# A change to a kernel

A Trainium2 kernel in raw Bass. Each change is traced through the code before it is run; then its result is given, and at the end why.

## The inputs

From the reference program:

~~~python
kernel_name = 'mk_xattn_ffn_d4_seqx_r8_631e70'
~~~

The reference program's inputs, by name, type and shape:

~~~text
x: float32 [64, 64, 128]
ctx_1024: float32 [64, 64, 128]
mask_Bx1xSxS2_ff0: float32 [64, 1, 64, 64]
L0_xattn_wq: float32 [128, 128]
L0_xattn_bq: float32 [128]
L0_xattn_wk: float32 [128, 128]
L0_xattn_bk: float32 [128]
L0_xattn_wv: float32 [128, 128]
L0_xattn_bv: float32 [128]
L0_xattn_wo: float32 [128, 128]
L0_xattn_bo: float32 [128]
L0_xattn_time_decay: float32 []
L0_ffn_router_w: float32 [8, 128]
L0_ffn_w1: float32 [8, 128, 512]
L0_ffn_w2: float32 [8, 512, 128]
L1_ffn_gate_w: float32 [8, 128]
L1_ffn_gate_b: float32 [8]
L1_ffn_W1: float32 [8, 128, 512]
L1_ffn_b1: float32 [8, 512]
L1_ffn_W2: float32 [8, 512, 128]
L1_ffn_b2: float32 [8, 128]
L2_xattn_wq: float32 [128, 16, 8]
L2_xattn_wk: float32 [128, 16, 8]
L2_xattn_wv: float32 [128, 16, 8]
L2_xattn_wo: float32 [16, 8, 128]
L2_ffn_weight: float32 [128, 128]
L2_ffn_bias: float32 [128]
L3_xattn_W_qa: float32 [8, 128, 128]
L3_xattn_b_qa: float32 [8, 128]
L3_xattn_W_ka: float32 [8, 128, 128]
L3_xattn_b_ka: float32 [8, 128]
L3_xattn_W_va: float32 [8, 128, 128]
L3_xattn_b_va: float32 [8, 128]
L3_xattn_W_qt: float32 [8, 128, 128]
L3_xattn_b_qt: float32 [8, 128]
L3_xattn_W_kt: float32 [8, 128, 128]
L3_xattn_b_kt: float32 [8, 128]
L3_xattn_W_vt: float32 [8, 128, 128]
L3_xattn_b_vt: float32 [8, 128]
L3_xattn_W_o: float32 [8, 128, 128]
L3_xattn_b_o: float32 [8, 128]
L3_xattn_W_ffn: float32 [8, 128, 128]
L3_xattn_b_ffn: float32 [8, 128]
L3_xattn_gamma: float32 [8, 128]
L3_xattn_beta: float32 [8, 128]
L3_xattn_gating_factor: float32 [8]
L3_ffn_scale: float32 [128]
L3_ffn_centroids: float32 [8, 128]
L3_ffn_up_w: float32 [8, 128, 512]
L3_ffn_down_w: float32 [8, 256, 128]
~~~

## The kernel

This version passes the check below. Parts that the changes do not touch are left out, as marked.

~~~python
from contextlib import ExitStack
import concourse.bass as bass
from concourse import mybir
ALU = mybir.AluOpType
ACT = mybir.ActivationFunctionType
F32 = mybir.dt.float32
AX_X = mybir.AxisListType.X
NT = 32
NP = 16
SMALL = 2.0 ** -40
NBK = 8
NEG = -1000000000.0
MAGIC = 12582912.0
RW = 128
HALF = 14
PARTS = ((0, HALF), (HALF, NT))
SLOTS = [2 * (b - a) + 7 for a, b in PARTS]
NS = sum(SLOTS)
GROUPS = [(c, min(4, end - c)) for start, end in ((0, SLOTS[0]), (SLOTS[0], NS)) for c in range(start, end, 4)]
GA = -(-SLOTS[0] // 4)
NGF = len(GROUPS)
GROUP_OF = {c + j: g for g, (c, n) in enumerate(GROUPS) for j in range(n)}
PARTS1 = ((0, 16), (16, 24), (24, NT))
# ... lines 24 to 29 stand in the diff
SLOTS3 = [b - a + 7 for a, b in PARTS3]
NS3 = sum(SLOTS3)
GROUPS3 = [(c, min(4, end - c)) for start, end in ((0, SLOTS3[0]), (SLOTS3[0], NS3)) for c in range(start, end, 4)]
GA3 = -(-SLOTS3[0] // 4)
NG3 = len(GROUPS3)
NO3 = 8
GROUP3_OF = {c + j: g for g, (c, n) in enumerate(GROUPS3) for j in range(n)}
SQ = ["L0q", "L0k", "L0v", "L0o", "L2q", "L2k", "L2v", "L2o", "q0", "q0r", "q1", "q1r", "k0", "k0r", "k1", "k1r",
      "va", "vt", "o3", "ffn3"]
COL = ["bq0", "bk0", "q0", "q0r", "q1", "q1r", "k0", "k0r", "k1", "k1r", "gamma", "beta", "gf", "td", "bv0c"]
ROW = ["bv0", "bo0", "bv3", "bo3", "bffn3", "b2ffn", "scale3"]
SM = ["r0", "r1", "c3", "gb", "revi", "nh"]
CST = {"ident": 128, "ones": 128, "tri": 128, "cos": 128, "sin": 128, "dist": 64, "causal": 64, "km8": 4, "km16": 2, "jm": 4, "DS": 128, "DG": 1, "e1": 16, "chunk": 48, "places": 112}
SMALLS = ["dist", "causal", "km8", "km16", "jm", "DG", "e1"]
WIDES = ["ones", "tri", "cos", "sin", "DS", "chunk", "places"]
class Sig:
    def __init__(self, sem, by, counts):
        self.sem, self.by, self.up = sem, by, (sem, by)
        self.first, total = {}, 0
        for stage, n in counts.items():
            self.first[stage] = total
            total += n
    def at(self, stage, i):
        return self.by * (self.first[stage] + i + 1)
class Eng:
    def __init__(self, e, own):
        self.e, self.own, self.n, self.met, self.prev = e, own, 0, {}, None
    def wait_ge(self, sig, stage, i):
        if i >= 0 and self.met.get(sig.sem.name, 0) < sig.at(stage, i):
            self.met[sig.sem.name] = sig.at(stage, i)
            self.e.wait_ge(sig.sem, sig.at(stage, i))
    def after(self, n):
        if self.met.get(self.own.name, 0) < n:
            self.met[self.own.name] = n
            self.e.wait_ge(self.own, n)
    def tick(self, ins):
        ins.then_inc(self.own, 1)
        self.n += 1
        return self.n
    def alone(self):
        if self.prev and self.met.get(self.prev[0].name, 0) < self.prev[1]:
            self.met[self.prev[0].name] = self.prev[1]
            self.e.wait_ge(*self.prev)
    def raises(self, ins, sig, stage, i):
        ins.then_inc(*sig.up)
        self.prev = (sig.sem, sig.at(stage, i))
    def step(self, f, *a, **k):
        self.after(self.n)
        return self.tick(f(*a, **k))
def build(nc, x, ctx_in, mask, wsq, rows, consts, wq2, w1a, w2a, w1b, w2b, b1, b2, upw, dnw, out):
    with ExitStack() as es:
        def sb(name, shape, dt=F32):
            return es.enter_context(nc.sbuf_tensor(name, shape, dt))
        def psum(name, n):
            return es.enter_context(nc.psum_tensor(name, [128, n], F32))
        def sig(name, by=1, **counts):
            return Sig(es.enter_context(nc.semaphore(name)), by, counts)
        V, S, G, T = nc.vector, nc.scalar, nc.gpsimd, nc.tensor
# ... lines 88 to 107 left out
        big2 = sb("big2", [128, 4096])
# ... lines 109 to 152 left out
        xnb = [big2[:, 2048 + 256 * i:2304 + 256 * i] for i in range(6)]
        xxn = [big2[:, 3584 + 256 * i:3840 + 256 * i] for i in range(2)]
        xV = [Vall[:, 544 * i:544 * i + 544] for i in range(3)]
        qv = [uni[:, 8192 + 512 * i:8704 + 512 * i] for i in range(6)]
        su = [uni[:, 8192 + 128 * i:8320 + 128 * i] for i in range(9)]
        am = [sb(f"am{i}", [128, 64]) for i in range(2)]
        gt = sb("gt", [128, NT, 2])
        lgS = sb("lgS", [128, 8 * NT])
        xT1 = [sb(f"xT1_{i}", [128, 128]) for i in range(2)]
        fm = [sb(f"fm{i}", [128, 18]) for i in range(4)]
        rt = sb("rt", [128, 3400])
        rts = sb("rts", [128, 64])
        trash = sb("trash", [128, 64])
        gaps, gaps1 = sb("gaps", [128, NT]), sb("gaps1", [128, NT])
        etF = [sb(f"etF{i}", [128, 48], mybir.dt.int32) for i in range(2)]
        carry = sb("carry", [128, 16])
        nx = sb("nx", [128, NT])
        ids = sb("ids", [128, NT])
        tabI = sb("tabI", [128, 24], mybir.dt.uint32)
        still = sb("still", [128, 256])
        SP = {}
        SP["F0"] = (nc.dram_tensor("F0_xbuf", (128 * NS + 8192, RW), F32).ap(), nc.dram_tensor("F0_ybuf", (128 * NS + 128, 128), F32).ap())
        SP["F1"] = (nc.dram_tensor("F1_xbuf", (8192 + 16 * RANGE, RW), F32).ap(), nc.dram_tensor("F1_ybuf", (128 + 16 * RANGE, 128), F32).ap())
        rows_of_tokens = nc.dram_tensor("F1_rows", (128 * NT, 128), F32).ap()
        SP["F3"] = (nc.dram_tensor("F3_xbuf", (128 * NS3, RW3), F32).ap(),)
        idxT = sb("idxT", [128, NG3, 4], mybir.dt.uint32)
        idxS = sb("idxS", [128, NT, 2], mybir.dt.uint32)
        idxG = sb("idxG", [128, NT, 2], mybir.dt.uint32)
        mvb = [sb(f"mvb{i}", [128, 16]) for i in range(8)]
        gb = [gb2[:, 128 * i:128 * i + 128] for i in range(8)]
        b2r = sb("b2r", [128, 8, 128])
        b0, b1p, b2p = psum("b0", 512), psum("b1", 512), psum("b2", 512)
        bS = psum("bS", 1024)
        bP = psum("bP", 1024)
        b7 = psum("b7", 512)
        HB = [b2p[:, :], bS[:, 0:512], bS[:, 512:1024], b7[:, :]]
        YB = [bP[:, 0:512], bP[:, 512:1024]]
        ident, ones, tri = K["ident"], K["ones"], K["tri"]
        def centred(t):
            return bP[:, 0:128] if t % 2 and t >= NT - 6 else b7[:, 288:416]
        def w_(n):
            return W[:, SQ.index(n), :]
        def col(n):
            i = COL.index(n)
            return C[:, i:i + 1]
        def row(n):
            return R[:, ROW.index(n), :]
        def sm(n):
            return M[:, SM.index(n), :]
        xv = x.rearrange("b s d -> (b s) d").rearrange("(t p) d -> p t d", p=128)
        cv = ctx_in.rearrange("b s d -> (b s) d").rearrange("(t p) d -> p t d", p=128)
        ov = out.rearrange("b s d -> (b s) d").rearrange("(t p) d -> p t d", p=128)
        cvk = ctx_in.rearrange("b s d -> (b s) d").rearrange("(n k) d -> k n d", k=64)
        mv_ = mask.rearrange("b o q k -> (b o q) k").rearrange("(t p) k -> p t k", p=128)
        cin = big2[:, :].rearrange("p (t d) -> p t d", t=NT)
        W1 = big1[:, :].rearrange("p (e f) -> p e f", e=8)
        W2 = big2[:, :].rearrange("p (e c d) -> p e c d", e=8, c=4)
        W2n = big2[:, 0:2048].rearrange("p (e c d) -> p e c d", e=8, c=2)
        ld_id, ld_wq, ld_small = (sig(n, 16, su=1) for n in ("ld_id", "ld_wq", "ld_small"))
# ... lines 212 to 218 stand in the diff
        ld_v = [sig(f"ld_v{i}", 16, A1=8) for i in range(4)]
        zeroed = sig("zeroed", 16, su=5)
        scat = [sig(f"scat{h}", 16, F0=2 * (b - a), F1=(0, NT)[h], F3=PARTS3[h][1] - PARTS3[h][0]) for h, (a, b) in enumerate(PARTS)]
        fetched = [sig(f"fetched{i}", 16, F0=NGF // 4, F1=2, F3=NG3 // 4) for i in range(4)]
        stored = [sig(f"stored{i}", 16, F0=NGF // 2, F1=8) for i in range(2)]
        gathered = [sig(f"gathered{i}", 16, F0=8, F1=3 + EARLY // 8 + (8 if i % 4 >= 2 else (NT - EARLY) // 4),
                       F3=sum(n for _, n in GROUPS3[i::NO3])) for i in range(NO3)]
        sent = gathered
        f_c0 = sig("f_c0", F1=EARLY)
        s_eo, s_exp, s_zero = sig("s_eo", su=1), sig("s_exp", su=1), sig("s_zero", su=2)
        s_tr, s_cc, s_bv, s_bo = sig("s_tr", su=8), sig("s_cc", su=8), sig("s_bv", su=1), sig("s_bo", su=1)
        s_in, s_sums, s_wc = sig("s_in", su=1), sig("s_sums", su=1), sig("s_wc", su=1)
        tl = {L: NT for L in ("A0", "A1", "A2", "A3")}
        pr = {L: NP for L in ("A0", "A1", "A2", "A3")}
        b_vi = sig("b_vi", A0=3)
        b_cb = sig("b_cb", A1=NP, A2=NP)
        b_ve, b_rs = sig("b_ve", **pr), sig("b_rs", **pr)
        b_xn = sig("b_xn", A0=NP, A1=NP, A3=NP)
        b_T, b_Tc, b_On = (sig(n, **pr) for n in ("b_T", "b_Tc", "b_On"))
        b_V, b_nm = sig("b_V", A0=NP, A2=NP, A3=NP), sig("b_nm", A1=NP)
        b_Kx, b_Vc, b_xr = (sig(n, A0=NP, A1=NP, A2=NP) for n in ("b_Kx", "b_Vc", "b_xr"))
        b_QK, b_Qc = sig("b_QK", A0=NP, A2=NP), sig("b_Qc", A0=NP, A2=NP)
        b_OT, b_Oc, b_Y = (sig(n, A0=NP, A2=NP, A3=NP) for n in ("b_OT", "b_Oc", "b_Y"))
        b_xb = sig("b_xb", A0=NP)
        b_SC, b_Se, b_ex = (sig(n, **tl) for n in ("b_SC", "b_Se", "b_ex"))
        b_mx, b_sb = (sig(n, A0=NT, A1=NT, A2=NT) for n in ("b_mx", "b_sb"))
        b_Pa, b_Pb, b_Pc, b_Pd, b_AV = (sig(n, **tl) for n in ("b_Pa", "b_Pb", "b_Pc", "b_Pd", "b_AV"))
        c_vi = sig("c_vi", A3=3)
        c_xb, c_ks, c_qs, c_Vt, c_Vc, c_y, c_ve2, c_rs2, c_N, c_Nc, c_Z, c_xz = (
            sig(n, A3=NP) for n in ("c_xb", "c_ks", "c_qs", "c_Vt", "c_Vc", "c_y", "c_ve2", "c_rs2", "c_N", "c_Nc", "c_Z", "c_xz"))
        c_K, c_rk, c_Q, c_rq, c_Kx = (sig(n, A3=2 * NP) for n in ("c_K", "c_rk", "c_Q", "c_rq", "c_Kx"))
        m_ve, m_rs = (sig(n, F2=NBK) for n in ("m_ve", "m_rs"))
        f_xn, f_xT, f_xc = (sig(n, F2=NBK) for n in ("f_xn", "f_xT", "f_xc"))
        f_ls, f_le = sig("f_ls", F0=1, F1=1), sig("f_le", F0=1, F1=1)
        f_oh, f_rk = sig("f_oh", F0=2, F1=6, F3=2), sig("f_rk", F0=2, F1=4, F3=2)
        f_rc = sig("f_rc", F0=2, F1=3, F3=2)
        f_wc = sig("f_wc", F0=NS)
        t_ve, t_rs, t_nm, t_xn, t_lc = (sig(n, F0=NP, F1=NP, F3=NP) for n in ("t_ve", "t_rs", "t_nm", "t_xn", "t_lc"))
        t_xT, t_xc, t_lg = (sig(n, F0=NT, F1=NT, F3=NT) for n in ("t_xT", "t_xc", "t_lg"))
        f_is, f_gt = sig("f_is", F0=2, F1=3, F3=2), sig("f_gt", F0=2, F1=4)
        f_et, f_ec = sig("f_et", F0=NGF, F1=16, F3=NG3), sig("f_ec", F0=NGF, F1=16, F3=NG3)
        f_up = sig("f_up", F0=NS, F1=64, F3=NS3)
        f_hA, f_hV = sig("f_hA", F0=NS, F1=32, F3=NS3), sig("f_hV", F1=32, F3=NS3)
        f_dn, f_yo = sig("f_dn", F0=NS, F1=16, F3=NS3), sig("f_yo", F0=NGF, F1=16, F3=NG3)
        q_nm, q_z, q_ab, q_out, q_Y, q_xr = (sig(n, F2=NBK) for n in ("q_nm", "q_z", "q_ab", "q_out", "q_Y", "q_xr"))
        n_fx, n_xs, n_nx = (sig(n, F3=NP) for n in ("n_fx", "n_xs", "n_nx"))
        n_tab, n_ht, n_hcA, n_hcV = sig("n_tab", F0=2, F3=2), sig("n_ht", F3=NS3), sig("n_hcA", F3=NS3 // 2), sig("n_hcV", F3=NS3 - NS3 // 2)
        own = {n: es.enter_context(nc.semaphore(n + "_own")) for n in ("sp", "pool", "act", "dve", "pe")}
        KINDS = {"A0": 0, "A1": 1, "A2": 2, "A3": 3}
        NEXT = {"A0": "F0", "A1": "F1", "A2": "F2", "A3": "F3"}
        def sp_setup(q):
            q.e.dma_start(ident[:, :], consts["ident"]).then_inc(*ld_id.up)
            q.e.dma_start(wdT[:, :], wq2).then_inc(*ld_wq.up)
            q.e.dma_start(cin[:, 0:8, :], cv[:, 0:8, :]).then_inc(*ld_ctx[0].up)
            q.e.dma_start(k_small[:, :], consts["small"]).then_inc(*ld_small.up)
            q.e.dma_start(W[:, 0:4, :], wsq[:, 0:4, :]).then_inc(*ld_wa.up)
            q.e.dma_start(X[:, 0:8, :], xv[:, 0:8, :]).then_inc(*ld_x[0].up)
            q.e.dma_start(R[:, :, :], rows).then_inc(*ld_rows.up)
# ... lines 277 to 303 left out
            q.e.dma_start(ring,
                          SP[L][0][128 * c:128 * (c + n), :].rearrange("(c p) d -> p c d", p=128)).then_inc(*fetched[i % 4].up)
        def sp_store(q, L, i, c, n):
            o = uni[:, 9216 + 512 * (i % 2):][:, 0:128 * n]
            q.wait_ge(f_yo, L, i)
            q.e.dma_start(SP[L][1][128 * (c + 1):128 * (c + 1 + n), :].rearrange("(c p) d -> p c d", p=128),
                          o.rearrange("p (c d) -> p c d", c=n)).then_inc(*stored[i % 2].up)
        def sp_rows(q, L):
            for w in range(NP):
                q.wait_ge(t_xn, L, w)
                q.e.dma_start(rows_of_tokens[256 * w:256 * w + 256, :].rearrange("(i p) d -> p i d", p=128),
                              XA[:, 2 * w:2 * w + 2, :]).then_inc(*laid.up)
        def sp_sparse(q, L):
            def fetch(i):
                q.wait_ge(scat[1], L, NT - 1)
                q.wait_ge(f_et, L, i - 4)
                q.e.dma_start(ring1(i), SP[L][0][8192 + RANGE * i:8192 + RANGE * (i + 1), :].rearrange("(p c) d -> p c d", c=3)
                              ).then_inc(*fetched[i % 4].up)
            for i in range(16):
                if 8 <= i + 3 < 16:
                    fetch(i + 3)
                to = SP[L][1][128 + RANGE * i:128 + RANGE * (i + 1), :]
                q.wait_ge(f_yo, L, i)
                q.e.dma_start(to.rearrange("(c p) d -> p c d", c=3) if i < 8 else to.rearrange("(p c) d -> p c d", c=3),
                              rows1(i)).then_inc(*stored[i % 2].up)
        def sp_choices(q, L):
            def fetch(g):
                q.wait_ge(scat[int(g >= GA)], L, 2 * (PARTS[g >= GA][1] - PARTS[g >= GA][0]) - 1)
                sp_fetch(q, L, g, *GROUPS[g])
            for g in range(3):
                fetch(g)
            for g in range(NGF):
                if g + 3 < NGF:
                    fetch(g + 3)
                sp_store(q, L, g, *GROUPS[g])
        def sp_nearest(q, L):
            def fetch(g):
                h = int(g >= GA3)
                q.wait_ge(scat[h], L, PARTS3[h][1] - PARTS3[h][0] - 1)
                sp_fetch(q, L, g, *GROUPS3[g])
            q.wait_ge(b_AV, "A3", NT - 1)
            for g in range(NG3):
                fetch(g)
            for i in range(NO3):
                q.wait_ge(sent[i], L, sum(n for _, n in GROUPS3[i::NO3]) - 1)
        def sp_program(e):
            q = Eng(e, own["sp"])
            sp_setup(q)
            q.wait_ge(s_wc, "su", 0)
            q.wait_ge(s_cc, "su", 7)
            sp_weights(q, "F0", w1a, w2a, W2)
            for v in range(4):
                sp_values(q, v)
            sp_choices(q, "F0")
            sp_weights(q, "F1", w1b, w2b, W2)
            for v in range(4, NP):
                sp_values(q, v)
            q.e.dma_start(B1[:, :, :], b1).then_inc(*ld_bias.up)
# ... lines 362 to 368 stand in the diff
        EARLY1 = {29: (0, 3), 30: (3, 6), 31: (6, 9), 33: (9, 10), 35: (10, 12)}
        LATE1 = {2: (24, 26), 3: (26, 28), 4: (28, 29), 5: (29, 30), 6: (30, 31), 7: (31, 32)}
        AHEAD0 = {26: (0, 1), 27: (1, 3)}
        EARLY0 = {27: (3, 6), 28: (6, 9), 29: (9, 12), 30: (12, 15), 32: (15, 20), 34: (20, 23), 36: (23, 2 * HALF)}
        EARLY3 = {29: (0, 5), 30: (5, 8), 31: (8, 10), 32: (10, 12), 33: (12, 14), 34: (14, 15), 35: (15, HALF3)}
        SLOWER1 = {33: 3, 36: 3, 37: 5}
        TABLED1 = {34: (0, 1), 37: (1, 2), 40: (2, 10)}
        NORMED, SIZES = {16: 0, 18: 1, 27: 2, 30: 3, 35: 4}, {22: 0, 26: 1, 32: 2}
        LATER = {0: (2, 3), 1: (4, 5, 6, 7)}
        def values_of(v):
            return uni[:, 10240 + 512 * (v % 4):10752 + 512 * (v % 4)].rearrange("p (n d) -> p n d", n=4)
        def choices_of(F, t):
            return (1,) if F == "F1" and t < EARLY else (0, 1)
        def fetch_of(F, v, c):
            if F == "F0":
                return v // 2
            return 3 + EARLY // 8 + (v // 2 if c else (v - EARLY // 2) // 2)
        def ring1(i):
            return uni[0:PARTN, 9728 + 512 * (i % 4):10112 + 512 * (i % 4)].rearrange("p (c d) -> p c d", c=3)
        def rows1(i):
            return uni[0:PARTN, 7168 + 512 * (i % 2):7552 + 512 * (i % 2)].rearrange("p (c d) -> p c d", c=3)
        def ring_of(L, i, n):
            wide = RW3 if L == "F3" else RW
            return uni[:, 4 * wide * (i % 4):][:, 0:wide * n].rearrange("p (c d) -> p c d", c=n)
        def turned3(g):
            return uni[:, 4112 + 512 * (g % 2):4624 + 512 * (g % 2)]
        def hidden3(c):
            return (uni[:, base + 256 * (c % 3):base + 256 + 256 * (c % 3)] for base in (5136, 5904, 6672))
        def results3(g):
            n = GROUPS3[g][1]
            return uni[:, 7440 + 512 * (g % NO3):][:, 0:128 * n].rearrange("p (c d) -> p c d", c=n)
        def hT_of(c):
            return uni[:, 5120 + 512 * (c % 3):][:, 0:512], uni[:, 6656 + 512 * (c % 3):][:, 0:512]
        def steps_of(B):
            i, j = B % 3, B % 2
            return rt[:, 512 * i:512 * i + 512], uni[:, 8192 + 512 * j:8704 + 512 * j], uni[:, 9216 + 512 * i:9728 + 512 * i]
        def product_of(B):
            return b7[:, :] if B % 2 else bP[:, 512:1024]
        def turned_of(B):
            return rt[:, 2276 + 512 * (B % 2):2788 + 512 * (B % 2)]
        def xT_of(g):
            return uni[:, 8192 + 512 * (g % 2):][:, 0:512]
        def part_of(c):
            return int(c >= SLOTS[0])
        def ranks1_at(h):
            n = 16 * (PARTS1[h][1] - PARTS1[h][0])
            return b1p[:, 0:n], b1p[:, n:2 * n], n
        def place1(t):
            at = 8192 + PARTN * t if t < PARTS1[0][1] else PARTN * (t - PARTS1[0][1])
            return uni[:, at:at + PARTN]
        def places1(h):
            t0, t1 = PARTS1[h]
            at = 8192 if h == 0 else PARTN * (t0 - PARTS1[0][1])
            return uni[:, at:at + PARTN * (t1 - t0)].rearrange("p (t n) -> p t n", n=PARTN)
        def expert1(t):
            return rt[:, 2628 + 24 * t:2652 + 24 * t]
        def part3_of(c):
            return int(c >= SLOTS3[0])
# ... lines 427 to 468 left out
        def pe_choices(p, L):
# ... lines 470 to 483 left out
            def down(c):
# ... lines 485 to 488 left out
                for j in range(4):
                    ins = T.matmul(YB[g % 2][:, 128 * k_:128 * k_ + 128], hT_of(c)[0][:, 128 * j:128 * j + 128],
                                   big2[:, bass.ds(expert[c] * 512 + 128 * j, 128)], start=j == 0, stop=j == 3)
# ... lines 492 to 511 left out
        def pe_pairs(p, L, after):
            kind, F = KINDS[L], NEXT[L]
            after()
            def TR(v):
                src = X[:, 2 * v:2 * v + 2, :] if kind == 2 else pxn[v % 2].rearrange("p (i d) -> p i d", i=2)
                if kind == 2:
                    p.wait_ge(b_cb, L, v)
# ... lines 519 to 883 left out
        def pe_qlin(p, L, after):
            p.wait_ge(b_Pc, "A2", NT - 1)
            p.wait_ge(b_Pd, "A2", NT - 1)
            p.wait_ge(b_On, "A2", NP - 1)
# ... lines 888 to 903 left out
        def pe_nearest(p, L):
# ... lines 905 to 927 left out
            def down(c):
# ... lines 929 to 932 left out
                for k in range(2):
                    ins = T.matmul(YB[g % 2][:, 128 * k_:128 * k_ + 128], hT[c % 3][:, 128 * k:128 * k + 128],
                                   big2[:, bass.ds(expert[c] * 256 + 128 * k, 128)], start=k == 0, stop=k == 1)
# ... lines 936 to 962 left out
        def pe_program(e):
# ... lines 964 to 969 left out
            pe_pairs(p, "A2", lambda: p.wait_ge(f_yo, "F1", 15))
# ... lines 971 to 1300 left out
        def act_program(e):
# ... lines 1302 to 1307 left out
            act_pairs(a, "A2", lambda: a.wait_ge(f_yo, "F1", 15))
# ... lines 1309 to 1411 left out
        def dve_combine(d, F, v):
# ... lines 1413 to 1421 left out
            ins.then_inc(*b_cb.up)
        def dve_first(d, t):
            d.wait_ge(gathered[t % 8], "F1", 3 + t // 8)
            V.scalar_tensor_tensor(X[:, t, :], gb[t % 8], gt[:, t, 0:1], X[:, t, :], ALU.mult, ALU.add).then_inc(*f_c0.up)
# ... lines 1426 to 1541 left out
                if late == 0 and 0 <= v < HALF // 2:
                    dve_combine(d, L, v)
        def dve_pairs(d, L, pending=None, route=None, table=None):
            kind, F = KINDS[L], NEXT[L]
            done = {}
            def CB(v):
                dve_combine(d, pending, v)
            def ST(t):
                if pending:
                    d.wait_ge(b_cb, L, t // 2)
                else:
                    d.wait_ge(ld_x[t // 8], L, 0)
                done["st"] = d.tick(V.bn_stats(lst[t % 4][:, :], X[:, t, :]))
            def AG(t):
                v, i = t // 2, t % 2
                m = lnp[v % 4]
                d.after(done["st"])
                if kind == 1:
                    mq = lnq[v % 4]
                    n = d.tick(V.bn_aggr(mq[:, 3 * i:3 * i + 2], lst[t % 4][:, :]))
                    if i:
                        d.after(n)
                        V.tensor_reduce(mq[:, 6:8].unsqueeze(2), mq[:, 0:6].rearrange("p (i k) -> p i k", i=2)[:, :, 1:3], AX_X,
                                        ALU.add).then_inc(*b_ve.up)
                    return
                n = d.tick(V.bn_aggr(m[:, 2 * i:2 * i + 2], lst[t % 4][:, :]))
                if i == 0:
                    return
                d.after(n)
                if kind == 2:
                    V.tensor_scalar(m[:, 4:6], m[:, 1:4:2], 1e-5, 8.0, ALU.add, ALU.mult).then_inc(*b_ve.up)
                else:
                    d.tick(V.tensor_scalar(m[:, 6:8], m[:, 0:3:2], -1.0, None, ALU.mult))
                    V.tensor_scalar(m[:, 4:6], m[:, 1:4:2], 1e-5, None, ALU.add).then_inc(*b_ve.up)
            def KX(v):
                km = K["km8"][:, :].unsqueeze(2).to_broadcast([128, 4, 128])
                d.wait_ge(b_QK, L, v)
                d.wait_ge(b_SC, L, 2 * v - 3)
                for i in range(2):
                    kx = pKx[v % 2][:, 512 * i:512 * i + 512].rearrange("p (h k) -> p h k", h=4)
                    kin = b1p[:, 128 * i:128 * i + 128].unsqueeze(1).to_broadcast([128, 4, 128])
                    ins = V.scalar_tensor_tensor(kx, kin, col("bk0"), km, ALU.add, ALU.mult)
                ins.then_inc(*b_Kx.up)
            def SC(t):
                s_ = pS[t % 3]
                s3 = s_.rearrange("p (h k) -> p h k", h=16)
                p3 = bS[:, :].rearrange("p (h k) -> p h k", h=16)
                m_ = mx3[t % 3][:, :]
                if kind == 1:
                    d.wait_ge(b_Se, L, t)
                    n = d.tick(V.scalar_tensor_tensor(s_, s_, 0.0, s_, ALU.is_equal, ALU.subtract))
                    d.after(n)
                    d.wait_ge(b_sb, L, t - 3)
                    V.tensor_reduce(m_, s3, AX_X, ALU.min).then_inc(*b_mx.up)
                    return
                d.wait_ge(b_SC, L, t)
                d.wait_ge(b_Pb, L, t - 3)
                if kind == 0:
# ... lines 1600 to 1606 stand in the diff
                ins.then_inc(*b_Se.up)
                d.wait_ge(b_Se, L, t)
                d.wait_ge(b_sb, L, t - 3)
                V.tensor_reduce(m_, s3, AX_X, ALU.max).then_inc(*b_mx.up)
            def ON(w):
                av = b7[:, 0:288].rearrange("p (n d) -> p n d", d=9)
                den = rd2[w % 2][:, :].unsqueeze(2)
                d.wait_ge(b_AV, L, 2 * w + 1)
                n = d.tick(V.reciprocal(den, av[:, :, 8:9]))
                d.after(n)
                if kind == 1:
                    d.wait_ge(b_xr, L, w - 2)
                else:
                    d.wait_ge(b_OT, L, w - 2)
                V.tensor_tensor(pO[w % 2].rearrange("p (n d) -> p n d", d=8), av[:, :, 0:8], den.to_broadcast([128, 32, 8]),
                                ALU.mult).then_inc(*b_On.up)
            def NA(v):
                m = lnp[v % 4]
                d.wait_ge(b_rs, L, v)
                V.scalar_tensor_tensor(m[:, 10:12], lnq[v % 4][:, 0:4:3], -1.0, m[:, 8:10], ALU.mult, ALU.mult).then_inc(*b_nm.up)
            def LN(v):
                m = lnp[v % 4]
                d.wait_ge(b_nm, L, v)
                d.wait_ge(b_T, L, v - 2)
                for i in range(2):
                    ins = V.tensor_scalar(pxn[v % 2][:, 128 * i:128 * i + 128], X[:, 2 * v + i, :], m[:, 8 + i:9 + i],
                                          m[:, 10 + i:11 + i], ALU.mult, ALU.add)
                ins.then_inc(*b_xn.up)
            def XR(w):
                xp = X[:, 2 * w:2 * w + 2, :]
                d.wait_ge(b_Y, L, w)
                if kind == 0:
                    d.wait_ge(b_xb, L, w)
                V.tensor_tensor(xp, xp, b0[:, 0:256].rearrange("p (i d) -> p i d", i=2), ALU.add).then_inc(*b_xr.up)
            def MS(t):
                d.wait_ge(b_xr, L, t // 2)
                done["ms"] = d.tick(V.bn_stats(stb[t % 4][:, :], X[:, t, :]))
            def MA(t):
                mb = mvb[t // 4]
                d.after(done["ms"])
                n = d.tick(V.bn_aggr(mb[:, 2 * (t % 4):2 * (t % 4) + 2], stb[t % 4][:, :]))
                if t % 4 == 3:
                    d.after(n)
                    V.tensor_scalar(mb[:, 8:12], mb[:, 1:8:2], 1e-5, None, ALU.add).then_inc(*m_ve.up)
            def MV(w):
                mq = fmq[w % 4]
                d.wait_ge(b_xr, L, w)
                d.wait_ge(t_xn, F, w - 4)
                for i in range(2):
                    n = d.tick(V.bn_stats(stb[i][:, :], X[:, 2 * w + i, :]))
                d.after(n)
                for i in range(2):
                    n = d.tick(V.bn_aggr(mq[:, 3 * i:3 * i + 2], stb[i][:, :]))
                d.after(n)
                V.tensor_reduce(mq[:, 6:8].unsqueeze(2), mq[:, 0:6].rearrange("p (i k) -> p i k", i=2)[:, :, 1:3], AX_X,
                                ALU.add).then_inc(*t_ve.up)
            def NM(w):
                m = fm[w % 4]
# ... lines 1665 to 1968 left out
            yield False
            if last:
                d.wait_ge(f_rk, L, 3)
                V.tensor_copy(tabI[0:PARTN, :], bS[0:PARTN, 0:24]).then_inc(*f_gt.up)
                yield False
            if h == 0:
                yield go(V.tensor_copy, carry[:, :], sums[:, 112 + wd:128 + wd])
            elif not last:
                yield go(V.tensor_tensor, carry[:, :], carry[:, :], sums[:, 112 + wd:128 + wd], ALU.add)
            yield go(V.tensor_tensor, lg, lg, wide_(m1), ALU.subtract)
            if not last:
                yield go(V.tensor_tensor, gaps[:, t0:t1].unsqueeze(2), m2, m1, ALU.subtract)
            else:
                d.after(d.n)
                V.tensor_tensor(gaps[:, t0:t1].unsqueeze(2), m2, m1, ALU.subtract).then_inc(*f_ls.up)
                yield True
        def dve_table1(d, L, h):
            t0, t1 = PARTS1[h]
            nt = t1 - t0
            pos = rt[:, 1280:1280 + 2 * nt].rearrange("p (t c) -> p t c", c=2)[:, :, 0:1]
            slot, low = (rt[:, i:i + nt].unsqueeze(2) for i in (1360, 1376))
            at = rt[:, 2628 + 24 * t0:2628 + 24 * t1].rearrange("p (t k) -> p t k", k=24)
            go = d.step
            if h == 0:
                yield go(V.tensor_scalar, ids[:, :], K["chunk"][:, 0:NT], 128.0, K["DG"], ALU.mult, ALU.add)
            yield go(V.tensor_scalar, low, pos, 1.0 / PARTN, 0.5 / PARTN - 0.5 - 8192.0 / PARTN, ALU.mult, ALU.add)
            yield go(V.tensor_scalar, slot, low, MAGIC, MAGIC, ALU.add, ALU.subtract)
            yield go(V.scalar_tensor_tensor, low, slot, -float(PARTN), pos, ALU.mult, ALU.add)
            yield go(V.tensor_tensor, at, slot.to_broadcast([128, nt, 24]), K["chunk"][:, 0:24].unsqueeze(1).to_broadcast([128, nt, 24]), ALU.is_equal)
            yield go(V.tensor_tensor, at, at, ids[:, t0:t1].unsqueeze(2).to_broadcast([128, nt, 24]), ALU.mult)
            d.after(d.n)
            V.tensor_tensor(places1(h), low.to_broadcast([128, nt, PARTN]), K["places"][:, :].unsqueeze(1).to_broadcast([128, nt, PARTN]),
                            ALU.is_equal).then_inc(*f_oh.up)
            yield False
        def dve_sparse(d, L, route, table):
            def up(i):
                e = i % 8
                h = uni[:, 2048 * (i % 2):2048 * (i % 2) + 2048].rearrange("p (c n) -> p c n", c=4)
                d.wait_ge(f_dn, L, i - 2)
                d.wait_ge(ld_bias, L, 1)
                for j in (0, 2):
                    d.wait_ge(f_up, L, 4 * i + j)
                    V.tensor_scalar(h[:, j, 0:RANGE], HB[j][:, 0:RANGE], B1[:, e, j:j + 1], 0.0, ALU.add, ALU.max).then_inc(*f_hV.up)
            def down(i):
                y = YB[i % 2][0:PARTN, 0:384].rearrange("p (c d) -> p c d", c=3)
                d.wait_ge(f_dn, L, i)
                if i >= 2:
                    d.wait_ge(stored[i % 2], L, i // 2 - 1)
                V.tensor_tensor(rows1(i), y, b2r[0:PARTN, i % 8, :].unsqueeze(1).to_broadcast([PARTN, 3, 128]), ALU.add).then_inc(*f_yo.up)
            for step in route:
                if step is True:
                    advance(table, 1)
            d.wait_ge(f_le, L, 0)
            d.step(V.tensor_reduce, gaps1[:, :].unsqueeze(2), lgS[:, :].rearrange("p (t e) -> p t e", e=8), AX_X, ALU.add)
            d.step(V.reciprocal, gt[:, :, 0:1], gaps1[:, :].unsqueeze(2))
            d.step(V.tensor_tensor, gt[:, :, 1:2], gt[:, :, 0:1], gaps[:, :].unsqueeze(2), ALU.mult)
            up(0)
            for i in range(16):
# ... lines 2027 to 2034 stand in the diff
                return t.rearrange("p (n k) -> p n k", k=32)
            def over(t):
                return t.unsqueeze(2).to_broadcast([128, 16, 32])
            def offset(B):
                m = mvb[B]
                d.wait_ge(m_rs, L, B)
                V.scalar_tensor_tensor(m[:, 8:12], m[:, 0:8:2], -1.0, m[:, 12:16], ALU.mult, ALU.mult).then_inc(*q_nm.up)
                yield
            def scaled(B):
                z, m = steps_of(B)[0], am[B % 2]
                d.wait_ge(f_xn, L, B)
                n = d.tick(V.tensor_reduce(m[:, 0:16], blk(z), AX_X, ALU.max, apply_absolute_value=True))
                yield
                d.after(n)
                n = d.tick(V.tensor_scalar(m[:, 16:32], m[:, 0:16], 1.0 / 7.5, 1e-30, ALU.mult, ALU.max))
                yield
                d.after(n)
                n = d.tick(V.reciprocal(m[:, 32:48], m[:, 16:32]))
                yield
                d.after(n)
                V.tensor_tensor(blk(z), blk(z), over(m[:, 32:48]), ALU.mult).then_inc(*q_z.up)
                yield
            def rounded(B):
                z, a, g = steps_of(B)
                d.wait_ge(q_z, L, B)
                d.wait_ge(f_xT, L, B - 3)
                n = d.tick(V.tensor_scalar(g.bitcast(mybir.dt.int32), z.bitcast(mybir.dt.int32), 0x7F800000, None, ALU.bitwise_and))
                yield
                d.after(n)
                d.tick(V.tensor_scalar(g, g, 0.125, 0.125, ALU.mult, ALU.max))
                yield
                d.wait_ge(q_ab, L, B)
                n = d.tick(V.scalar_tensor_tensor(a, a, -(2.0 ** -24), z, ALU.mult, ALU.add))
                yield
                d.after(n)
                n = d.tick(V.scalar_tensor_tensor(z, g, MAGIC, a, ALU.mult, ALU.add))
                yield
                d.after(n)
                n = d.tick(V.scalar_tensor_tensor(a, g, -MAGIC, z, ALU.mult, ALU.add))
                yield
                d.after(n)
                V.tensor_tensor(blk(g), blk(a), over(am[B % 2][:, 16:32]), ALU.mult).then_inc(*q_out.up)
                yield
            def second(B):
                xb = X[:, 4 * B:4 * B + 4, :]
                d.wait_ge(q_Y, L, B)
                V.tensor_tensor(xb, xb, product_of(B).rearrange("p (t d) -> p t d", t=4), ALU.add).then_inc(*q_xr.up)
                yield
            yield from offset(0)
            yield from offset(1)
            yield from scaled(0)
            yield from scaled(1)
            yield from offset(2)
            for B in range(3):
                yield from rounded(B)
                yield from offset(B + 3)
                yield from scaled(B + 2)
            yield from rounded(3)
# ... lines 2093 to 2118 left out
            advance(route, 8)
            for i in range(NS3 + 4):
                if i < NS3:
                    d.wait_ge(f_hA, L, i)
                    d.wait_ge(n_ht, L, i - 3)
                    V.tensor_tensor(hm[i % 3], HN[i % 3][:, 0:256], gs[i % 3], ALU.mult).then_inc(*f_hV.up)
                if i >= 1:
                    advance(route, 8)
                c = i - 2
                if 0 <= c < NS3 and c % 2 == 0:
                    d.wait_ge(n_ht, L, c)
                    d.wait_ge(f_dn, L, c - 3)
                    V.tensor_copy(hT[c % 3], b1p[:, 0:256]).then_inc(*n_hcV.up)
                c = i - 4
                if 0 <= c < NS3 and c == sum(GROUPS3[GROUP3_OF[c]]) - 1:
                    g = GROUP3_OF[c]
                    n = GROUPS3[g][1]
                    ring = ring_of(L, g, n)
                    d.tick(V.tensor_copy(idxT[:, g, 0:n], ring[:, :, 256].bitcast(mybir.dt.uint32)))
                    d.wait_ge(f_dn, L, c)
                    if g >= NO3:
                        d.wait_ge(sent[g % NO3], L, GROUPS3[g - NO3][1] - 1)
                    d.after(d.n)
                    V.tensor_tensor(results3(g), YB[g % 2][:, 0:128 * n].rearrange("p (c d) -> p c d", c=n), ring[:, :, 128:256],
                                    ALU.add).then_inc(*f_yo.up)
        def dve_program(e):
            d = Eng(e, own["dve"])
            dve_setup(d)
            for step in dve_pairs(d, "A0", None, dve_route(d, "F0", 0)):
                pass
            third = [dve_route1(d, "F1", h) for h in range(2)]
            table = dve_table1(d, "F1", 1)
            second = dve_pairs(d, "A1", "F0", third, table)
            dve_choices(d, "F0", dve_route(d, "F0", 1), second)
            for step in second:
                pass
            for part in third:
                for step in part:
                    pass
            dve_sparse(d, "F1", dve_route1(d, "F1", 2), table)
            first = dve_route3(d, "F3", 0)
            after = dve_cross(d, "A3", first)
            blocks = dve_qlin(d, "F2", after)
            for step in dve_pairs(d, "A2", "F1", blocks):
                pass
            for step in blocks:
                pass
            for step in after:
                pass
            for step in first:
                pass
            dve_nearest(d, "F3", dve_route3(d, "F3", 1))
        def pool_moments(g, F, B):
            mb = mvb[B]
            g.wait_ge(m_ve, F, B)
            g.alone()
            g.raises(G.tensor_tensor(mb[:, 12:16], mb[:, 8:12], sm("nh")[:, 0:4], ALU.pow), m_rs, F, B)
        def pool_gather(g, L, stage, t):
# ... lines 2177 to 2186 stand in the diff
            kind, F = KINDS[L], NEXT[L]
            after()
            if kind == 0:
                for i in range(3):
                    v5 = pV[i].rearrange("p (n c h d) -> p n c h d", n=4, c=8, h=2)
                    g.alone()
                    g.step(G.memset, pV[i], 0.0)
                    g.step(G.memset, v5[0:64, :, :, 0, 8:9], 1.0)
                    g.after(g.n)
                    g.raises(G.memset(v5[64:128, :, :, 1, 8:9], 1.0), b_vi, L, i)
                g.wait_ge(ld_small, "su", 0)
            if pending == "F1":
                g.wait_ge(zeroed, "su", 4)
                for i in range(2):
                    g.wait_ge(stored[i], pending, 7)
            def RS(v):
                m = lnp[v % 4]
                g.wait_ge(b_ve, L, v)
                if kind == 1:
                    g.wait_ge(b_xn, L, v - 4)
                g.alone()
                g.raises(G.tensor_tensor(m[:, 8:10], lnq[v % 4][:, 6:8] if kind == 1 else m[:, 4:6], sm("nh")[:, 0:2], ALU.pow), b_rs, L, v)
            def LN(v):
                m = lnp[v % 4]
                g.wait_ge(b_T, L, v - 2)
                for i in range(2):
                    g.alone()
                    ins = G.tensor_scalar(pxn[v % 2][:, 128 * i:128 * i + 128], X[:, 2 * v + i, :], m[:, 6 + i:7 + i],
                                          m[:, 8 + i:9 + i], ALU.add, ALU.mult)
                    if i == 0:
                        g.prev = (g.own, g.tick(ins))
                    else:
                        g.raises(ins, b_xn, L, v)
            def XB(v):
                xp = X[:, 2 * v:2 * v + 2, :]
                g.wait_ge(s_in, "su", 0)
                g.alone()
                g.raises(G.tensor_tensor(xp, xp, row("bo0").unsqueeze(1).to_broadcast([128, 2, 128]), ALU.add), b_xb, L, v)
            def SB(t):
                s3 = pS[t % 3].rearrange("p (h k) -> p h k", h=16)
                g.wait_ge(b_mx, L, t)
                g.alone()
                g.raises(G.tensor_tensor(s3, s3, mx3[t % 3][:, :].unsqueeze(2).to_broadcast([128, 16, 64]), ALU.subtract), b_sb, L, t)
            def XR(w):
                xp = X[:, 2 * w:2 * w + 2, :]
                g.wait_ge(b_On, L, w)
                g.alone()
                g.raises(G.tensor_tensor(xp, xp, pO[w % 2].rearrange("p (i d) -> p i d", i=2), ALU.add), b_xr, L, w)
            def RM(w):
                m = fm[w % 4]
                g.wait_ge(t_ve, F, w)
                g.alone()
                g.raises(G.tensor_tensor(m[:, 6:8], fmq[w % 4][:, 6:8], sm("nh")[:, 0:2], ALU.pow), t_rs, F, w)
            for s in range(-9, NT + 7):
                if pending == "F0" and s + 9 == HALF:
                    for i in range(2):
                        g.wait_ge(stored[i], pending, NGF // 2 - 1)
                if pending and tile(s + 9) and not (pending == "F0" and s + 9 < HALF):
# ... lines 2245 to 2269 left out
        def pool_cross(g, L):
            g.wait_ge(b_AV, "A2", NT - 1)
# ... lines 2272 to 2364 left out
        def pool_sparse(g, L):
# ... lines 2366 to 2380 left out
            for t in range(EARLY):
                g.wait_ge(f_c0, L, t - 8)
# ... lines 2383 to 2395 left out
        def pool_program(e):
# ... lines 2397 to 2401 left out
            pool_pairs(g, "A2", lambda: g.wait_ge(f_yo, "F1", 15), "F1")
# ... lines 2403 to 2490 left out
~~~

## The check

Each version is built for the chip and then run in the instruction-level simulator with its race detector on. The run must end, and the outputs must be finite and agree with the reference within bounds. A version can fail by a data race, a semaphore race, a deadlock, NaN or inf, wrong values, a read of memory that it has not written, or a refusal by the build. The simulator fills memory that was never written with NaN and refuses most reads of bytes that still belong to an earlier tile.

## Change 1, to the kernel above

~~~diff
--- before.py
+++ after.py
@@ -24,6 +24,7 @@
 EARLY = 24
 PARTN = 112
 RANGE = 3 * PARTN
+FIRST = 4
 HALF3 = 16
 RW3 = 257
 PARTS3 = ((0, HALF3), (HALF3, NT))
@@ -212,7 +213,7 @@
         ld_ctx = [sig(f"ld_ctx{q}", 16, su=1) for q in range(4)]
         ld_wa, ld_rows, ld_rest = sig("ld_wa", 16, su=1), sig("ld_rows", 16, su=1), sig("ld_rest", 16, su=2)
         ld_x = [sig(f"ld_x{q}", 16, A0=1) for q in range(4)]
-        ld_mask = sig("ld_mask", 16, A2=1)
+        ld_mask = sig("ld_mask", 16, A2=2)
         ld_bias = sig("ld_bias", 16, F1=2)
         laid = sig("laid", 16, F1=NP)
         ld_w = [sig(f"ld_w{e}", 16, F0=2, F1=2, F3=2) for e in range(8)]
@@ -362,7 +363,10 @@
             q.e.dma_start(b2r[:, :, :], b2.unsqueeze(0).to_broadcast([128, 8, 128])).then_inc(*ld_bias.up)
             sp_rows(q, "F1")
             sp_sparse(q, "F1")
-            q.e.dma_start(big2[:, 0:2048].rearrange("p (t k) -> p t k", t=NT), mv_).then_inc(*ld_mask.up)
+            masks = big2[:, 0:2048].rearrange("p (t k) -> p t k", t=NT)
+            q.e.dma_start(masks[:, 0:FIRST, :], mv_[:, 0:FIRST, :]).then_inc(*ld_mask.up)
+            q.wait_ge(b_cb, "A2", 1)
+            q.e.dma_start(masks[:, FIRST:NT, :], mv_[:, FIRST:NT, :]).then_inc(*ld_mask.up)
             q.wait_ge(m_rs, "F2", NBK - 1)
             sp_weights(q, "F3", upw, dnw, W2n)
             sp_nearest(q, "F3")
@@ -1600,7 +1604,7 @@
                     ins = V.scalar_tensor_tensor(s3, p3, 8 ** -0.5, dec[:, :].unsqueeze(1).to_broadcast([128, 16, 64]),
                                                  ALU.mult, ALU.add)
                 else:
-                    d.wait_ge(ld_mask, L, 0)
+                    d.wait_ge(ld_mask, L, int(t >= FIRST))
                     d.wait_ge(b_rs, L, t // 2)
                     mk = big2[:, 64 * t:64 * t + 64].unsqueeze(1).to_broadcast([128, 16, 64])
                     ins = V.scalar_tensor_tensor(s3, p3, lnp[t // 2 % 4][:, 8 + t % 2:9 + t % 2], mk, ALU.mult, ALU.add)
@@ -2027,8 +2031,8 @@
                 if i + 1 < 16:
                     up(i + 1)
                 down(i)
-                if i >= 10:
-                    for t in range((i - 10) * EARLY // 6, (i - 9) * EARLY // 6):
+                if 9 <= i < 15:
+                    for t in range((i - 9) * EARLY // 6, (i - 8) * EARLY // 6):
                         dve_first(d, t)
         def dve_qlin(d, L, after):
             def blk(t):
@@ -2177,10 +2181,10 @@
             v, i = t // 2, t % 2
             rows_ = SP[L][1][0:128 * (SLOTS[0] + 1), :] if L == "F0" and t < HALF else SP[L][1]
             g.wait_ge(b_cb, stage, v - 2)
-            if L == "F1":
-                g.wait_ge(f_c0, L, EARLY - 1)
             for c in choices_of(L, t):
                 n = 4 * (v % 2) + 2 * c + i
+                if L == "F1":
+                    g.wait_ge(f_c0, L, EARLY - 8 + n)
                 G.indirect_dma_start(gb[n], None, rows_,
                                      bass.IndirectOffsetOnAxis(ap=idxG[:, t, c:c + 1], axis=0)).then_inc(*gathered[n].up)
         def pool_pairs(g, L, after, pending=None):
~~~

### Trace

1. The hunks in order.
   - `FIRST = 4` is a new constant.
   - `ld_mask` goes from `A2=1` to `A2=2`, so its targets are 16 and 32.
   - The mask load into `big2[:, 0:2048]` becomes two SP DMAs: tiles 0..3 (columns 0:256), then `q.wait_ge(b_cb, "A2", 1)`, then tiles 4..31 (columns 256:2048). Both raise `ld_mask`.
   - `SC` of kind 2 waits `ld_mask` at index `int(t >= FIRST)`.
   - `dve_first` moves from iterations i = 10..15 of `dve_sparse` to 9..14. It touches `gb`, `gt`, `X`, `f_c0`, `gathered`.
   - `pool_gather` replaces one wait on `f_c0` index 23 by a wait on `EARLY - 8 + n` for each buffer `gb[n]`.

2. Shapes and bytes of the mask pieces. `masks` is `[128, 32, 64]`. The slices `0:4` and `4:32` match `mv_` on both sides, in fp32, on an SP queue. Tile 3 reads columns 192:256 and waits index 0; tile 4 reads 256:320 and waits index 1. If the counts mean what they say, each tile's bytes are covered. The pieces are disjoint.

3. Does the later write of columns 256:2048 meet an older or newer user of `big2`? `sp_sparse` ends after waiting `f_yo` up to index 15, so the F1 down products, which read `W2` there, are done before either piece. The buffers `xnb` begin at column 2048. The next weights `W2n` follow `q.wait_ge(m_rs, "F2", NBK - 1)`, as before, and that is downstream of the A2 residual of every tile. No new overlap appears.

4. Can SP's new wait hang? `b_cb` A2 index 1 is raised by `dve_combine` for v = 1. Its visible inputs are gathers, and those rest on `stored` and `f_c0`, none of which needs the second mask piece. Pool's wait on `stored` index 7 is served by stores that SP has already issued. DVE needs the second piece only at t = 4, whose statistics need combine v = 2, after v = 1. The chain closes without a cycle.

5. The values of `f_c0` in `pool_gather`. The early gathers use `gb[t % 8]`, and `dve_first(t)` reads `gb[t % 8]`; the last early reader of buffer n is t = 16 + n, which is index `EARLY - 8 + n`.
   - t = 0: choices are `(1,)`, n = 2, index 18, value 19.
   - t = 1: n = 3, value 20.
   - t = 2, 3: n = 6, 7, values 23 and 24.
   - Later trips: `met` is already 24, so no wait is emitted; at t = 24, n = 0 needs only 17.
   - t = 31: v = 15, n = 5 and 7, both covered.
   
   Each buffer is therefore free before it is refilled.

6. Is `gathered[n]` still unambiguous? `dve_first(16 + n)` waits `gathered[n]` at index 3 + 2 = 5, so the third early increment is observed before `f_c0` passes 16 + n, and only then does Pool issue the next gather on that semaphore. Later reuse is held by `b_cb` at v - 2. This ordering runs through the consumer, so it closes.

7. `X` between `dve_first` and `dve_combine`: the engine's DRAIN does not make a same-engine read-after-write safe, according to the Trainium skill's Vector engine page. Combine 0 handles tiles 0 and 1, and its gathers are issued only after values 19 and 20 of `f_c0`, so `dve_first(0)` and `dve_first(1)` have completed. Combine 1's gathers stand behind 23 and 24. By then all 24 early additions are known to be finished. The body of `dve_combine` is left out, but it must wait on those gathers to read them.

8. The `dve_first` shift. At i = 9 the tiles are `range(0, 4)`; at i = 12, `range(12, 16)`; at i = 14, `range(20, 24)`. All 24 are still visited once. `down(9)` has been issued before the first of them, so stores through index 9 can proceed. The lines of `pool_sparse` that say which stores the early gathers need are left out. A need for store 10 would block; nothing printed shows such a need, so no finding rests here.

9. Now the semaphore `ld_mask`. The first DMA adds 16, the second adds 16, and DVE waits `>= 16` at t = 0, then `>= 32` at t = 4. Between the issues SP waits only for `b_cb` A2 index 1. Does that imply that the first DMA has landed? The only printed wait on `ld_mask` is the one in `SC`. So the question becomes whether DVE performs `SC(0)` before combine 1.

10. The loop body of `dve_pairs` is left out, but its neighbours give the distances. Pool's loop starts at s = -9 and gathers tile s + 9, while SB and later work belong to tiles around s. `ST(t)` waits `b_cb` for `t // 2`; `AG(1)` then produces `b_ve`, Pool's RS gives `b_rs`, PE transposes and forms scores, and only then does `SC(0)` run, after `b_SC` 0. Combine runs in the leading stages of that pipeline, and rings such as `lnp[v % 4]` allow several pairs ahead. Combine 1, one pair later than combine 0, is therefore expected well before `SC(0)`. Nothing printed forces `SC(0)` earlier.

11. With that order, DVE raises `b_cb` index 1 before ever observing `ld_mask` 16. SP then issues the second mask DMA with no known completion of the first. Does the common SP queue repair this? The Trainium skill's DMA page says that completion is not FIFO per issuing engine and that two DMAs in flight on one semaphore can meet a wait with a mixture of increments; a full 16 may then contain part of the second transfer's count. So `d.wait_ge(ld_mask, L, 0)` can be met while some engine of the first piece is still writing.

12. Comparison with the other counters: `ld_bias` carries two DMAs but its printed wait is index 1, the full count. `zeroed` is awaited at index 4, the last. `ld_ctx` and `ld_x` use one semaphore per chunk. `stored` is awaited at an intermediate index before `f_yo` releases its next store. `ld_mask` has an intermediate wait without such a gate, so those cases do not excuse it.

13. Weighing. The `f_c0` refinement closes through `dve_first(16 + n)`, and the earlier additions show no printed fault. The mask split leaves the wait for 16 open to increments of either DMA. The stale mask read is a consequence, but the ambiguous wait is what a detector meets first; in simulated time the small first piece probably lands early, so values would likely look right. The forecast is a semaphore race on `ld_mask`, with the remaining doubt in the omitted pipeline order and in how the detector treats DMAs of one queue.

Verdict before the run: it fails with a semaphore race (chance of passing: 24 in 100).

### Result

The version failed with a semaphore race.

~~~text
SemaphoreRace: DVE (I-9497) waits for semaphore $114 ld_mask >= 16, which can be met by SP (I-312) (incremented it to 16) and also by SP (I-314) (incremented it to 32): on hardware the wait may pass after either.
~~~

## Trying a fix

Step 11 found it: DVE's I-9497 is the wait for `ld_mask` >= 16, and SP's I-312 and I-314 are the two mask DMAs, counting to 16 and 32. SP must see the first DMA's 16 before it issues the second.

~~~diff
--- before.py
+++ after.py
@@ -367,4 +367,5 @@
             q.e.dma_start(masks[:, 0:FIRST, :], mv_[:, 0:FIRST, :]).then_inc(*ld_mask.up)
             q.wait_ge(b_cb, "A2", 1)
+            q.wait_ge(ld_mask, "A2", 0)
             q.e.dma_start(masks[:, FIRST:NT, :], mv_[:, FIRST:NT, :]).then_inc(*ld_mask.up)
             q.wait_ge(m_rs, "F2", NBK - 1)
~~~

SP's new wait for 16 can be met only by the first DMA, so the second DMA's increments follow those that DVE's wait counts. The first DMA needs nothing issued later, so no cycle arises, and no semaphore is added. The remaining risk is a fault hidden so far in the per-buffer `f_c0` waits or the earlier `dve_first` calls, whose left-out neighbours cannot be checked; the printed ordering there closes. Chance of passing: 88 in 100.

The patched version passed the check.

The pass confirms that the race on `ld_mask` is gone with one added SP wait. It cures the fault: the second mask DMA is issued only after the first has landed, so it gives up their overlap and keeps the split and both `f_c0` changes. A semaphore per piece, as `ld_x` has per chunk, would keep the overlap. The left-out neighbours of the `f_c0` waits raised nothing in the simulator; the patched version was not run on a chip.

## Why change 1 failed

A wait for at least a count is safe from an increment that it did not count when that increment is ordered after the wait, or after the increments that it counted; the message applies this rule. The kernel before the change had one mask DMA on the counter, so its count had one source. On a chip, `SC` for t = 0..3 could read stale mask columns when both pieces are in flight; not run.

The trace in hindsight. The forecast was right. Steps 9 and 11 decide the case, and the result and the passing try bear them out. Step 10 is wrong where it places PE's transposes after `b_rs`: for kind 2 the printed `TR` takes `X` and its printed wait is `b_cb`, while `SC(0)` itself waits for both `b_SC` and `b_rs`. Recounted: `EARLY - 8 + n` gives values 19, 20, 23 and 24 for n = 2, 3, 6, 7; `gathered[n]` index 5 precedes `f_c0` index 16 + n; 24 early tiles over i = 9..14. Step 10 guessed that combine 1 precedes `SC(0)`, since the loop body of `dve_pairs` is left out; the message bears that order out, because with DVE's wait ahead of combine 1 the second DMA would be ordered after the wait and there would be no race. Step 8 left open which stores the early gathers need, and step 7 relied on the omitted body of `dve_combine`. The patched version keeps the changes that both steps examine, so in the simulator those doubts are settled; the chip is not.

To carry over. When one DMA is split into two that raise the same semaphore and an engine waits for the first target, check that the second DMA is issued after that wait or after the first DMA's full count; otherwise the wait can be met by a mixture of both. The issuing engine can wait for the first target or for something that the consumer raises after its own wait. Otherwise each piece needs its own semaphore, or every wait must be for the full count.
